# A change to a kernel

A Trainium2 kernel in raw Bass. Each change is traced through the code before it is run; then its result is given, and at the end why.

## The inputs

From the reference program:

~~~python
kernel_name = 'mk_decoder_preln_d1_seqx_r2_241b6b'
~~~

The reference program's inputs, by name, type and shape:

~~~text
x: float32 [8, 224, 512]
ctx_1024: float32 [8, 750, 512]
L0_attn_mask: int32 [2, 1024]
L0_attn_q_w: float32 [512, 512]
L0_attn_q_b: float32 [512]
L0_attn_k_w: float32 [512, 512]
L0_attn_k_b: float32 [512]
L0_attn_v_w: float32 [512, 512]
L0_attn_v_b: float32 [512]
L0_attn_out_w: float32 [512, 512]
L0_attn_out_b: float32 [512]
L0_xattn_Wq: float32 [512, 512]
L0_xattn_bq: float32 [512]
L0_xattn_Wkv: float32 [512, 1024]
L0_xattn_bkv: float32 [1024]
L0_xattn_Wo: float32 [512, 512]
L0_xattn_bo: float32 [512]
L0_ffn_Wr: float32 [8, 512]
L0_ffn_br: float32 [8]
L0_ffn_Wl1: float32 [8, 512, 2048]
L0_ffn_bl1: float32 [8, 2048]
L0_ffn_Wl2: float32 [8, 1024, 512]
L0_ffn_bl2: float32 [8, 512]
L0_ffn_biases_N: float32 [8]
~~~

## The kernel

This version passes the check below. Parts that the changes do not touch are left out, as marked.

~~~python
from contextlib import ExitStack
import numpy as np
import concourse.bass as bass
from concourse import mybir
F32 = mybir.dt.float32
F32R = mybir.dt.float32r
I32 = mybir.dt.int32
U32 = mybir.dt.uint32
ALU = mybir.AluOpType
ACT = mybir.ActivationFunctionType
AX = mybir.AxisListType
P = 128
BANK = 512
B, S, D = 8, 224, 512
CTX = 750
KT = D // P
HEADS, DH = 16, 32
GROUPS = HEADS // 4
QR = S // 2
CR = CTX // 6
TOK = B * S
# ... lines 22 to 24 left out
STEPS = B * GROUPS
DMA = 16
# ... lines 27 to 32 left out
def as_f32(ap):
    return ap.bitcast(F32)
# ... lines 35 to 40 left out
class Core:
# ... lines 42 to 56 left out
    def sb(self, name, shape, dt=F32):
        return self.stack.enter_context(self.nc.sbuf_tensor(name, shape, dt))
    def bank(self, name):
        return self.stack.enter_context(self.nc.psum_tensor(name, [P, BANK], F32))
    def sem(self, name):
        self.sems.append(self.nc.alloc_semaphore(name=name))
        return self.sems[-1]
EXPERTS, HID = 8, 1024
TILES = TOK // QR
STEP_ROWS = P
# ... lines 67 to 75 left out
HCH = 4
HC = HID // HCH
def opening_phase(nc, sems, *, x, ctx, weights, biases, q, k, v, middle, w_raw, xh, k_lin_out, k_hot_out, q_rows_out, first_qk, first_ctx, first_max, ident):
# ... lines 79 to 112 left out
    with Core(nc, sems) as c:
# ... lines 114 to 144 left out
        w_ready = {n: c.sem(f"p_{n}_ready") for n in ("m_wk", "m_wv", "m_wq")}
# ... lines 146 to 149 left out
        bias_loaded = c.sem("p_bias_loaded")
# ... lines 151 to 175 left out
        with nc.Block() as block:
# ... lines 177 to 239 left out
            def _(pool):
# ... lines 241 to 245 left out
                def load_x(ch):
                    if ch >= 2:
                        pool.wait_ge(t_ready, turn_at["h", ch - 2, KT - 1] + 1)
                        pool.sem_inc(turn, 1)
                    pool.dma_start(xh[:, ch % 2, :, :], x[N * ch:N * ch + N, :].rearrange(rows_p, p=QR)).then_inc(x_loaded[ch % 2], DMA)
# ... lines 251 to 286 left out
            def _(pe):
# ... lines 288 to 315 left out
                def turn_h(ch, kk):
                    bank = bank_for_turn("h", ch, kk)
                    for t in range(TT):
                        if kk == 0:
                            pe.wait_ge(h_ready, TT * ch + t + 1)
                        last = pe.transpose(bank[:, QR * t:QR * t + QR], xh[:, ch % 2, t, P * kk:P * kk + P], ident[0:QR, 0:QR])
                    last.then_inc(t_ready, 1)
# ... lines 323 to 428 left out
            def _(dve):
# ... lines 430 to 450 left out
                def moments(ch):
# ... lines 452 to 464 left out
                def hidden(ch):
                    dve.wait_ge(std_done, ch + 1)
                    dve.reciprocal(rstd[:, :], std[:, :]).then_inc(rstd_done, 1)
                    dve.wait_ge(rstd_done, ch + 1)
                    for t in range(TT):
                        row = xh[:, ch % 2, t, :]
                        dve.tensor_scalar(row, row, mv[:, t, 0:1], rstd[:, t:t + 1], ALU.subtract, ALU.mult).then_inc(h_ready, 1)
# ... lines 472 to 560 left out
def middle_phase(nc, sems, *, x, ctx, middle, biases, q1, k1, v1, k2, v2, q2, x1, k_lin, k_hot, q_rows, first, second, part_max, row_max, ident):
# ... lines 562 to 570 left out
    SLOTS = 3
    RING, VR = 3, 2
    NK = S // QR
# ... lines 574 to 594 left out
        for hh in range(4):
# ... lines 596 to 625 left out
    with Core(nc, sems, clears=True) as c:
# ... lines 627 to 634 left out
        out_bias = c.sb("m_out_bias", [P, D])
# ... lines 636 to 641 left out
        prob = c.sb("m_prob", [QR, 4, NK, S])
        prob_sum = c.sb("m_prob_sum", [QR, 4, S])
        k_const, head_row = prob_sum[0:KB, 0, :], prob_sum[0:KB, 1, 0:4]
        o_f = c.sb("m_o_f", [P, S])
        o_split = c.sb("m_o_split", [P, 2, GROUPS, S], F32R)
# ... lines 647 to 659 left out
        or_bank = c.bank("m_or_bank")
# ... lines 661 to 666 left out
        bias_loaded = c.sem("m_bias_loaded")
# ... lines 668 to 687 left out
        pv_done = c.sem("m_pv_done")
        rinv_ready = c.sem("m_rinv_ready")
        of_ready = c.sem("m_of_ready")
        osplit_hi = c.sem("m_osplit_hi")
        osplit_ready = c.sem("m_osplit_ready")
# ... lines 693 to 703 left out
        with nc.Block() as block:
            @block.sync
            def _(sp):
                def load_qk(s):
                    b, g, i = s // GROUPS, s % GROUPS, (s - 1) % SLOTS
                    if s > SLOTS:
                        sp.wait_ge(st_ready, 4 * (s - SLOTS + 1))
                        sp.sem_inc(turn, 1)
                    for r, (q_part, k_part) in enumerate(zip(QUERY_PARTS, KEY_PARTS)):
                        rows = slice(DH * r, DH * r + DH)
                        for tile, dram, part in ((q_at[s], q1, q_part), (k_at[s], k1, k_part)):
                            sp.dma_start(as_f32(tile[rows, :, :]), dram[g, part, :, S * b:S * b + S]
                                         .rearrange("(h p) t -> p h t", p=DH)).then_inc(qk_loaded[i], DMA)
                def load_v(s):
                    b, g, i = s // GROUPS, s % GROUPS, s % SLOTS
                    if s >= SLOTS:
                        sp.wait_ge(pv_done, s - SLOTS + 1)
                        sp.sem_inc(turn, 1)
                    sp.dma_start(v_sb[:, i, :, :], v1[S * b:S * b + S, P * g:P * g + P]
                                 .rearrange(rows2, p=QR)).then_inc(v_loaded[i], DMA)
# ... lines 724 to 798 left out
            def _(pool):
# ... lines 800 to 806 left out
                def load_x(b):
                    if b:
                        pool.wait_ge(t_ready, turn_at["h", b - 1, KT - 1] + 1)
                        pool.sem_inc(turn, 1)
                    pool.dma_start(xh[:, :, :], x[S * b:S * b + S, :].rearrange(rows2, p=QR)).then_inc(x_loaded, DMA)
# ... lines 812 to 815 left out
                def split_o(s):
                    g = s % GROUPS
                    pool.wait_ge(of_ready, s + 1)
                    if s >= GROUPS and g == 0:
                        pool.wait_ge(o_ready, prod_at["out", s // GROUPS - 1, 1] + 1)
                    pool.tensor_copy(o_split[:, 0, g, :], o_f[:, :]).then_inc(osplit_hi, 1)
                    pool.wait_ge(osplit_hi, s + 1)
                    pool.tensor_tensor(o_split[:, 1, g, :], o_f[:, :], as_f32(o_split[:, 0, g, :]), ALU.subtract).then_inc(osplit_ready, 1)
                def sums(s, hh):
                    pool.wait_ge(exp_done, 4 * s + hh + 1)
                    if s:
                        pool.wait_ge(pv_done, s)
                    pool.tensor_tensor(prob_sum[:, hh, :], prob[:, hh, 0, :], prob[:, hh, 1, :], ALU.add).then_inc(sum_done, 1)
# ... lines 829 to 860 left out
            def _(pe):
# ... lines 862 to 890 left out
                def turn_h(b, blocks):
                    pe.wait_ge(h_ready, (b + 1) * 2)
                    for kk in blocks:
                        bank = bank_for_turn("h", b, kk)
                        for t in range(2):
                            last = pe.transpose(bank[:, QR * t:QR * t + QR], xh[:, t, P * kk:P * kk + P], ident[0:QR, 0:QR])
                        last.then_inc(t_ready, 1)
# ... lines 898 to 919 left out
                def project_out(b):
                    pe.wait_ge(osplit_ready, (b + 1) * GROUPS)
                    for t in range(2):
                        bank = bank_for_products("out", b, t)
                        cols = slice(QR * t, QR * t + QR)
                        products(bank[0:QR, :], [(o_split[:, 0, g, cols], o_split[:, 1, g, cols], w_hi["wo"][:, g, :], w_lo["wo"][:, g, :])
                                                 for g in range(GROUPS)]).then_inc(o_ready, 1)
# ... lines 927 to 954 left out
                def values(s):
# ... lines 956 to 958 left out
                    if s:
                        pe.wait_ge(of_ready, s)
# ... lines 961 to 970 left out
                    last.then_inc(pv_done, 1)
# ... lines 972 to 1037 left out
            def _(act):
# ... lines 1039 to 1047 left out
                def exp(s, hh):
                    n = 4 * s + hh
                    act.wait_ge(st_ready, n + 1)
                    act.activation(prob[:, hh, :, :], st_bank[n % 2][0:QR, 0:NK * S].rearrange("p (t q) -> p t q", t=NK), ACT.Exp).then_inc(exp_done, 1)
# ... lines 1052 to 1101 left out
            def _(dve):
                def turned_lo(key, lo, hi, width):
                    n = turn_at[key]
                    dve.wait_ge(thi_ready, split_at[key] + 1)
                    dve.tensor_tensor(lo, t_bank[n % 2][:, 0:width], as_f32(hi), ALU.subtract).then_inc(t_split, 1)
                def unit_done(n):
                    ch, m = unit_of(n)
                    u = prod_at["ctx", ch, m]
                    if m < KT:
                        i = (ch * KT + m) % RING
                        dve.wait_ge(ohi_ready, hi_at["ctx", ch, m] + 1)
                        dve.scalar_tensor_tensor(kt_lo[:, i, :], o_bank[u % 2][:, 0:CN], b_col[:, 0, m:m + 1], as_f32(kt_hi[:, i, :]),
                                                 ALU.add, ALU.subtract).then_inc(o_free, 1)
# ... lines 1115 to 1126 left out
                def normalise(s):
                    dve.wait_ge(pv_done, s + 1)
                    if s:
                        dve.wait_ge(osplit_ready, s)
                    dve.reciprocal(o_f[:, :], or_bank[:, S:2 * S]).then_inc(rinv_ready, 1)
                    dve.wait_ge(rinv_ready, s + 1)
                    dve.tensor_tensor(o_f[:, :], or_bank[:, 0:S], o_f[:, :], ALU.mult).then_inc(of_ready, 1)
                def residual(b):
                    dve.wait_ge(xb_ready, b + 1)
                    if b:
                        dve.wait_ge(x1_stored, b * DMA)
                    for t in range(2):
                        u = prod_at["out", b, t]
                        dve.wait_ge(o_ready, u + 1)
                        dve.tensor_tensor(x_new[:, t, :], o_bank[u % 2][0:QR, :], xh[:, t, :], ALU.add).then_inc(o_free, 1)
                def moments(b):
                    dve.wait_ge(o_free, prod_at["out", b, 1] + 1)
                    for t in range(2):
                        dve.bn_stats(bn[:, t, :], x_new[:, t, :]).then_inc(bn_done, 1)
                    for t in range(2):
                        dve.wait_ge(bn_done, 2 * b + t + 1)
                        dve.bn_aggr(mv[:, t, :], bn[:, t, :]).then_inc(ag_done, 1)
                def hidden(b):
                    dve.wait_ge(std_done, b + 1)
                    dve.reciprocal(rstd[:, :], std[:, :]).then_inc(rstd_done, 1)
                    dve.wait_ge(rstd_done, b + 1)
                    for t in range(2):
                        dve.tensor_scalar(xh[:, t, :], x_new[:, t, :], mv[:, t, 0:1], rstd[:, t:t + 1], ALU.subtract, ALU.mult).then_inc(h_ready, 1)
# ... lines 1155 to 1157 left out
                def queries_lo(b):
                    for m in range(KT):
                        u = prod_at["q", b, m]
                        dve.wait_ge(ohi_ready, hi_at["q", b, m] + 1)
                        dve.scalar_tensor_tensor(qt_lo[:, m, :], o_bank[u % 2][:, 0:S], b_col[:, 1, m:m + 1], as_f32(qt_hi[:, m, :]),
                                                 ALU.add, ALU.subtract).then_inc(o_free, 1)
# ... lines 1164 to 1166 left out
                for s in range(STEPS):
                    if s == 1:
                        dve.wait_ge(bias_loaded, 2 * DMA)
# ... lines 1170 to 1215 left out
def cross_phase(nc, sems, *, q, k, v, x1, k_lin, k_hot, q_rows, first, second, third, w_out, b_out, w_route, b_route, choice_bias, x2, h_out, own_rows, first_h, routing, places, experts, signals, part_max, w1, w2, ident):
    NK, RP = CTX // CR, 3
# ... lines 1218 to 1222 left out
    SLOTS = GROUPS
# ... lines 1224 to 1226 left out
    z, pick, mask, before = routing
    rows, x_row, table, table_sb = places["rows"], places["x_row"], places["table"], places["table_sb"]
    w1_raw, w2_raw, w1_hi, w1_lo = (experts[n] for n in ("w1_raw", "w2_raw", "w1_hi", "w1_lo"))
    w2_hi, xT_hi, xT_lo = experts["w2_hi"], experts["xT_hi"], experts["xT_lo"]
# ... lines 1231 to 1233 left out
    STORING = 25
    def first_units(s):
        return range(RP) if s > 1 else (RP - 1,)
    s_at, st_at = {}, {}
    def note(table, *key):
        table[key] = len(table)
    for hh in range(4):
# ... lines 1241 to 1243 left out
        for hh in range(4):
# ... lines 1245 to 1267 left out
    with Core(nc, sems) as c:
# ... lines 1269 to 1276 left out
        prob = [c.sb("a_prob0", [CR, 4, NK, S])]
        part_sum = [c.sb("a_part_sum0", [CR, 4, 2, S])]
# ... lines 1279 to 1284 left out
        o_f = c.sb("a_o_f", [P, S])
        o_split = c.sb("a_o_split", [P, 2, GROUPS, S], F32R)
        w_raw = rows
        out_bias = c.sb("a_out_bias", [P, D])
# ... lines 1289 to 1291 left out
        wr_raw = c.sb("a_wr_raw", [EXPERTS, D])
        wr_T = c.sb("a_wr_T", [P, KT, EXPERTS])
        r_bias = c.sb("a_r_bias", [QR, EXPERTS])
        c_bias = c.sb("a_c_bias", [QR, EXPERTS])
# ... lines 1296 to 1333 left out
        or_bank = [c.bank(f"a_or_bank{i}") for i in range(2)]
# ... lines 1335 to 1339 left out
        d_ready = c.sem("a_d_ready")
        dlo_ready = c.sem("a_dlo_ready")
# ... lines 1342 to 1347 stand in the diff
        xb_ready = c.sem("a_xb_ready")
        last_xb_ready = c.sem("a_last_xb_ready")
        whi_ready = c.sem("a_whi_ready")
        w_ready = c.sem("a_w_ready")
        s_ready = c.sem("a_s_ready")
        s_free = c.sem("a_s_free")
# ... lines 1354 to 1357 left out
        pv_done = c.sem("a_pv_done")
        rinv_ready = c.sem("a_rinv_ready")
        of_ready = c.sem("a_of_ready")
        osplit_hi = c.sem("a_osplit_hi")
        osplit_ready = c.sem("a_osplit_ready")
# ... lines 1363 to 1377 left out
        w1hi_ready, w1_ready, x_row_ready = signals["w1hi_ready"], signals["w1_ready"], signals["x_row_ready"]
        w2hi_ready, t_ready, xhi_ready, t_free = signals["w2hi_ready"], signals["t_ready"], signals["xhi_ready"], signals["t_free"]
# ... lines 1380 to 1386 stand in the diff
                def load_qk(s):
                    b, g, i = s // GROUPS, s % GROUPS, s % SLOTS
# ... lines 1389 to 1391 left out
                    for r, (q_part, k_part) in enumerate(zip(QUERY_PARTS, KEY_PARTS)):
                        rows = slice(DH * r, DH * r + DH)
                        sp.dma_start(as_f32(q_st[i][rows, :, :]), q[g, q_part, :, S * b:S * b + S]
                                     .rearrange("(h p) t -> p h t", p=DH)).then_inc(qk_loaded[i], DMA)
                        sp.dma_start(as_f32(k_st[i][rows, :, :]), k[g, k_part, :, CTX * b:CTX * b + CTX]
                                     .rearrange("(h p) t -> p h t", p=DH)).then_inc(qk_loaded[i], DMA)
                def load_v(s):
                    b, g, i = s // GROUPS, s % GROUPS, s % SLOTS
                    if s >= SLOTS:
                        sp.wait_ge(pv_done, s - SLOTS + 1)
                        sp.sem_inc(turn, 1)
                    tiles = v[CTX * b:CTX * b + CTX, P * g:P * g + P].rearrange("(t p) d -> p t d", p=CR)
                    for p0, p1 in row_parts(CR):
                        sp.dma_start(v_sb[p0:p1, i, :, :], tiles[p0:p1, :, :]).then_inc(v_loaded[i], DMA)
                def store_x2(b):
                    sp.wait_ge(s_free, s_at["out", b, 1] + 1)
# ... lines 1408 to 1413 left out
                def load_rows(i):
                    sp.dma_start(as_f32(k_st[i][KQ:KD, :, :]), k_lin[i].rearrange("h r c -> r h c")).then_inc(rows_loaded[i], DMA)
                    sp.dma_start(as_f32(k_st[i][KD:KB, :, :]), k_hot).then_inc(rows_loaded[i], DMA)
                    sp.dma_start(as_f32(q_st[i][KQ:KD, :, :]), q_rows).then_inc(rows_loaded[i], DMA)
# ... lines 1418 to 1430 left out
                load_v(0)
                for i in range(LOADED, SLOTS):
# ... lines 1433 to 1451 stand in the diff
                        for own in own_rows:
                            sp.dma_start(own, places["zeros"][:, :]).then_inc(zeros_stored, DMA)
# ... lines 1454 to 1469 left out
            def _(pool):
# ... lines 1471 to 1475 left out
                def load_x(b):
                    if b >= 2:
                        pool.wait_ge(st_ready, st_at["h", b - 2, 1] + 1)
                        pool.wait_ge(h_stored, (b - 1) * DMA)
                        pool.sem_inc(turn, 1)
                    elif b:
                        pool.wait_ge(w_ready, KT)
                        pool.sem_inc(turn, 1)
                    pool.dma_start(xh[b % 2][:, :, :], x1[S * b:S * b + S, :].rearrange(rows2, p=QR)).then_inc(x_loaded, DMA)
                def add_out_bias(b):
# ... lines 1486 to 1496 stand in the diff
                            pool.wait_ge(st_free, st_at["s", s, hh, 2] + 1)
                            pool.wait_ge(sum_done, sums_before(s) + 2 * hh + 1)
                            pool.tensor_tensor(part_sum[w][:, hh, :, :], part_sum[w][:, hh, :, :], prob[w][:, hh, 4:6, :], ALU.add).then_inc(sum_done, 1)
                def split_o(s):
                    g = s % GROUPS
                    pool.wait_ge(of_ready, s + 1)
                    if s >= GROUPS and g == 0:
                        pool.wait_ge(s_ready, s_at["out", s // GROUPS - 1, 1] + 1)
                    pool.tensor_copy(o_split[:, 0, g, :], o_f[:, :]).then_inc(osplit_hi, 1)
                    pool.wait_ge(osplit_hi, s + 1)
                    pool.tensor_tensor(o_split[:, 1, g, :], o_f[:, :], as_f32(o_split[:, 0, g, :]), ALU.subtract).then_inc(osplit_ready, 1)
# ... lines 1508 to 1524 left out
                def store_entries(go, n0, n1):
                    pool.wait_ge(entries_ready, go + 1)
                    if go == 0 and n0 == 0:
                        pool.wait_ge(zeros_stored, 3 * DMA)
                    pool.sem_inc(turn, 1)
                    for t, j in (divmod(n, 2) for n in range(n0, n1)):
                        pool.indirect_dma_start(table, bass.IndirectOffsetOnAxis(ap=place[go][:, j, t:t + 1], axis=0), entry[go][:, j, t, :], None).then_inc(entries_stored, DMA)
# ... lines 1532 to 1548 left out
                then(pool.memset(eps[:, :], EPS))
                then(pool.memset(before[:, 0, :], 0.0))
                pool.sem_inc(const_ready, 1)
# ... lines 1552 to 1580 stand in the diff
                    fetch(st)
            @block.tensor
            def _(pe):
                def s_next(*key):
                    n = s_at[key]
                    if n >= SB:
                        pe.wait_ge(s_free, n - SB + 1)
# ... lines 1588 to 1647 left out
                def values(s):
                    i, w = s % SLOTS, s % 2
                    bank = or_bank[w]
                    pe.wait_ge(st_free, st_at["s", s, 3, 1] + 1)
                    pe.wait_ge(v_loaded[i], (s // SLOTS + 1) * (v_parts * DMA))
                    if s >= 2:
                        pe.wait_ge(of_ready, s - 1)
                    for t in range(NK):
                        if t == 4:
                            pe.wait_ge(st_free, st_at["s", s, 3, 2] + 1)
                        for hh in range(4):
                            pe.matmul(bank[DH * hh:DH * hh + DH, 0:S], v_sb[:, i, t, DH * hh:DH * hh + DH], prob[w][:, hh, t, :],
                                      start=(t == 0), stop=(t == NK - 1), skip_group_check=True)
                    if s + 2 < STEPS:
                        turn_max(s + 2)
# ... lines 1663 to 1679 stand in the diff
                        pe.matmul(bank[0:QR, :], o_split[:, 0, g, cols], w_hi[:, g, :], start=(g == 0), stop=False)
                        pe.matmul(bank[0:QR, :], o_split[:, 0, g, cols], w_lo[:, g, :], start=False, stop=False)
                        last = pe.matmul(bank[0:QR, :], o_split[:, 1, g, cols], w_hi[:, g, :], start=False, stop=(g == GROUPS - 1))
                    if g1 == GROUPS:
# ... lines 1684 to 1693 left out
                def turn_h(b):
                    pe.wait_ge(h_ready, 2 * (b + 1))
                    for half in range(2):
                        bank = st_next("h", b, half)
                        for j in range(2):
                            kk = 2 * half + j
                            for t in range(2):
# ... lines 1701 to 1707 stand in the diff
                    last.then_inc(st_ready, 1)
                def route(b):
                    pe.wait_ge(st_free, st_at["h", b, 1] + 1)
                    if b == 0:
                        pe.wait_ge(st_free, st_at["wr",] + 1)
                    bank = s_next("route", b)
                    for t in range(2):
                        for kk in range(KT):
                            last = pe.matmul(bank[0:QR, EXPERTS * t:EXPERTS * t + EXPERTS], hT[:, kk // 2, kk % 2, QR * t:QR * t + QR], wr_T[:, kk, :],
                                             start=(kk == 0), stop=(kk == KT - 1))
                    last.then_inc(s_ready, 1)
# ... lines 1719 to 1721 left out
                for s in range(-1, STEPS):
                    for hh in range(4):
# ... lines 1724 to 1730 left out
                        if hh % 2 == 0 and batch_at(s, 1) is not None:
                            project_out(batch_at(s, 1), hh // 2)
                        if hh == 3 and batch_at(s, 2) is not None:
                            turn_h(batch_at(s, 2))
                        if hh == 0 and batch_at(s, 3) is not None:
                            route(batch_at(s, 3))
                        if s in GOES and hh == RANKED[s]:
                            ranks(s)
                    if s >= 0:
# ... lines 1740 to 1755 stand in the diff
                    n = st_at["max", s]
                    act.wait_ge(st_ready, n + 1)
                    act.activation(q_st[s % SLOTS][KQ:KB, :, :], st_bank[n % SB][0:8, 0:S].unsqueeze(1).broadcast_to([8, 4, S]),
                                   ACT.Copy, scale=-1.0).then_inc(st_free, 1)
                def exp(s, hh, u):
                    n = st_at["s", s, hh, u]
                    if s >= 2 and hh == 0 and u == 0:
                        act.wait_ge(pv_done, s - 1)
                    act.wait_ge(st_ready, n + 1)
                    act.activation(prob[s % 2][:, hh, 2 * u:2 * u + 2, :], st_bank[n % SB][0:CR, 0:2 * S].rearrange("p (e q) -> p e q", e=2),
                                   ACT.Exp).then_inc(st_free, 1)
                def hidden_copy(b):
                    for half in range(2):
                        n = st_at["h", b, half]
                        act.wait_ge(st_ready, n + 1)
                        act.activation(hT[:, half, :, :], st_bank[n % SB][:, 0:2 * S].rearrange("p (j q) -> p j q", j=2), ACT.Copy).then_inc(st_free, 1)
# ... lines 1772 to 1796 left out
                for s in range(-1, STEPS):
                    for hh in range(4):
# ... lines 1799 to 1816 left out
                        if hh == 3 and batch_at(s, 2) is not None:
                            hidden_copy(batch_at(s, 2))
# ... lines 1819 to 1822 left out
                for q in range(HCH):
                    if q == 2:
                        act.wait_ge(pv_done, STEPS - 1)
                    act.wait_ge(w1_loaded[q], 2 * DMA)
                    act.activation(w1_hi[q][:, :, :, :], w1_raw[:, q, :, :, :], ACT.Copy).then_inc(w1hi_ready, 1)
                act.wait_ge(pv_done, STEPS)
                for q in range(HCH):
# ... lines 1830 to 1838 stand in the diff
                def then(instruction):
                    done[0] += 1
                    instruction.then_inc(chain, 1)
                    dve.wait_ge(chain, done[0])
                def diagonal_rests(g):
                    for hd in range(4 * g, 4 * g + 4, 2):
                        dve.wait_ge(d_ready, hd + 1)
                        dve.tensor_tensor(d_lo[:, hd // 2, :], d_f[:, hd % 4 // 2, :], as_f32(d_hi[:, hd, :]), ALU.subtract).then_inc(dlo_ready, 1)
                def maxima(s, hh):
                    for n in first_units(s):
                        at = s_at["s", s, hh, n]
# ... lines 1850 to 1855 left out
                        dve.tensor_reduce(out, scores, AX.X, ALU.max).then_inc(s_free, 1)
                def row_maxima(s):
                    dve.wait_ge(s_free, s_at["s", s, 3, RP - 1] + 1)
# ... lines 1859 to 1861 left out
                def normalise(s):
                    bank = or_bank[s % 2]
                    dve.wait_ge(pv_done, s + 1)
                    if s:
                        dve.wait_ge(of_ready, s)
                    dve.reciprocal(rinv[:, :], bank[:, S:2 * S]).then_inc(rinv_ready, 1)
                    dve.wait_ge(rinv_ready, s + 1)
                    if s:
                        dve.wait_ge(osplit_ready, s)
                    dve.tensor_tensor(o_f[:, :], bank[:, 0:S], rinv[:, :], ALU.mult).then_inc(of_ready, 1)
                def residual(b, t):
# ... lines 1873 to 1877 left out
                        if b:
                            dve.wait_ge(x2_stored, b * DMA)
# ... lines 1880 to 1890 stand in the diff
                    if 0 in tiles:
                        dve.wait_ge(std_done, b + 1)
                        dve.reciprocal(rstd[:, :], std[:, :]).then_inc(rstd_done, 1)
# ... lines 1894 to 1901 stand in the diff
                def choose(b0, b1, part):
                    t0, n = 2 * b0, 2 * (b1 - b0)
                    tiles = slice(t0, t0 + n)
                    TE = [QR, n, EXPERTS]
                    if part == 0:
                        dve.wait_ge(s_free, s_at["route", b1 - 1] + 1)
                        then(dve.tensor_tensor(zb[:, 0:n, :], z[:, tiles, :], c_bias[:, :].unsqueeze(1).broadcast_to(TE), ALU.add))
# ... lines 1909 to 1911 left out
                    elif part == 1:
# ... lines 1913 to 1915 left out
                    elif part == 2:
                        then(dve.tensor_copy(top_f[:, 0:n, :], top_i[:, 0:n, :]))
                        for j in range(2):
                            last = dve.tensor_tensor(pick[j][:, tiles, :], iota_e[:, 0:n, :], top_f[:, 0:n, j].unsqueeze(2).broadcast_to(TE), ALU.is_equal)
# ... lines 1920 to 1926 left out
                def slots(s, part):
# ... lines 1928 to 1931 left out
                    if part == 0:
# ... lines 1933 to 1938 left out
                        dve.tensor_tensor(row[:, 0:n, :], bank[0:QR, 0:n * EXPERTS].rearrange("p (t e) -> p t e", e=EXPERTS),
                                          places["first_slot"][:, :].unsqueeze(1).broadcast_to(TE), ALU.add).then_inc(s_free, 1)
                        dve.wait_ge(s_free, at + 1)
# ... lines 1942 to 1954 left out
                    else:
                        then(dve.tensor_reduce(zmax[:, 0:n], z[:, t0:t1, :], AX.X, ALU.max))
                        dve.tensor_tensor(zs[:, 0:n, :], z[:, t0:t1, :], zmax[:, 0:n].unsqueeze(2).broadcast_to(TE), ALU.subtract).then_inc(exp_in, 1)
                def weights(s, part):
# ... lines 1959 to 1967 left out
                    elif part in (1, 2):
# ... lines 1969 to 1976 left out
                def split_w1(q):
                    dve.wait_ge(w1hi_ready, q + 1)
                    dve.tensor_tensor(w1_lo[q][:, :, :, :], w1_raw[:, q, :, :, :], as_f32(w1_hi[q][:, :, :, :]), ALU.subtract).then_inc(w1_ready, 1)
# ... lines 1980 to 1983 left out
                row_maxima(0)
                diagonal_rests(2)
# ... lines 1986 to 1993 stand in the diff
                            maxima(s + 2, hh)
                        if s == -1 and hh == 2:
                            diagonal_rests(3)
                        if s == 13:
                            if hh == 0:
                                choose(0, 2, 0)
                                choose(0, 2, 1)
                            elif hh == 2:
                                choose(0, 2, 2)
                                choose(0, 2, 3)
                            elif hh == 3:
                                choose(0, 2, 4)
# ... lines 2006 to 2034 left out
                        if s in (19, 27) and hh:
                            choose((s - 11) // 4, (s - 11) // 4 + 2, hh - 1)
                        if s in (20, 28) and hh < 2:
                            choose((s - 12) // 4, (s - 12) // 4 + 2, hh + 3)
# ... lines 2039 to 2044 left out
                    if 1 <= s < STEPS - 1:
                        normalise(s - 1)
# ... lines 2047 to 2050 left out
                dve.wait_ge(x_loaded, B * DMA)
                dve.wait_ge(sum_done, sums_before(STEPS))
                dve.tensor_tensor(xh[1][:, :, :], xh[1][:, :, :], out_bias[0:QR, :].unsqueeze(1).broadcast_to([QR, 2, D]),
# ... lines 2054 to 2083 stand in the diff
    HT = HC // P
    z, pick, mask, before = routing
    rows, x_row, table, table_sb = places["rows"], places["x_row"], places["table"], places["table_sb"]
    own_row, zeros = places["own_row"], places["zeros"]
    w1_raw, w2_raw, w1_hi, w1_lo = (experts[n] for n in ("w1_raw", "w2_raw", "w1_hi", "w1_lo"))
    w2_hi, xT_hi, xT_lo = experts["w2_hi"], experts["xT_hi"], experts["xT_lo"]
    x_in, y_sb = rows[:, 0:2, :], rows[:, 2:4, :]
    with Core(nc, sems, clears=True) as c:
# ... lines 2092 to 2145 left out
        w2hi_ready, t_ready, xhi_ready, t_free = signals["w2hi_ready"], signals["t_ready"], signals["xhi_ready"], signals["t_free"]
        c.sems += w1_loaded + w2_loaded + x_loaded + [w1hi_ready, w1_ready, x_row_ready, w2hi_ready, t_ready, xhi_ready, t_free]
# ... lines 2148 to 2173 left out
        def load_b1(engine, expert, slot):
            engine.dma_start(b1_row[:, slot, :, :], b1[bass.ds(expert, 1), :].rearrange("o (h n) -> (o h) n", h=2).partition_broadcast(P)).then_inc(b1_loaded[slot], DMA)
        def load_b2(engine, expert, slot):
            engine.dma_start(b2_row[:, slot, :], b2[bass.ds(expert, 1), :].rearrange("o d -> (o d)").partition_broadcast(P)).then_inc(b2_loaded[slot], DMA)
# ... lines 2178 to 2183 left out
        with nc.Block() as block:
# ... lines 2185 to 2240 left out
            def _(pe):
                def turn(st, slot, uses):
                    pe.wait_ge(x_loaded[slot], uses * DMA)
                    pe.wait_ge(t_free, st + 1)
# ... lines 2245 to 2247 left out
                def up(st, q, slot):
                    pe.wait_ge(w1_ready, st * HCH + q + HCH + 1)
                    pe.wait_ge(u_free, st * HCH + q + 1)
                    if q == 0:
                        pe.wait_ge(t_free, st + 3)
# ... lines 2253 to 2298 left out
            def _(act):
                def turn(st, slot):
                    act.wait_ge(t_ready, st + 2)
                    act.activation(xT_hi[:, slot, :, :], t_bank[slot][:, :].rearrange("p (k n) -> p k n", k=KT), ACT.Copy).then_inc(xhi_ready, 1)
# ... lines 2303 to 2310 left out
                def split_w1(st, q):
                    act.wait_ge(w1_loaded[q], (st + 1) * (2 * DMA))
                    act.wait_ge(up_ready, st * HCH + q + 1)
                    act.activation(w1_hi[q][:, :, :, :], w1_raw[:, q, :, :, :], ACT.Copy).then_inc(w1hi_ready, 1)
# ... lines 2315 to 2373 left out
            def _(pool):
                def split_w2(st, q):
                    pool.wait_ge(w2hi_ready, st * HCH + q + 1)
                    pool.tensor_tensor(w2_lo[:, q, :, :], w2_raw[:, q, :, :], as_f32(w2_hi[:, q, :, :]),
                                       ALU.subtract).then_inc(w2_ready, 1)
# ... lines 2379 to 2456 left out
            def _(dve):
                def turn(st, slot):
                    dve.wait_ge(xhi_ready, st + 1)
                    dve.tensor_tensor(xT_lo[:, slot, :, :], t_bank[slot][:, :].rearrange("p (k n) -> p k n", k=KT),
                                      as_f32(xT_hi[:, slot, :, :]), ALU.subtract).then_inc(t_free, 1)
                def split_w1(st, q):
                    dve.wait_ge(w1hi_ready, st * HCH + q + 1)
                    dve.tensor_tensor(w1_lo[q][:, :, :, :], w1_raw[:, q, :, :, :], as_f32(w1_hi[q][:, :, :, :]),
                                      ALU.subtract).then_inc(w1_ready, 1)
# ... lines 2466 to 2475 left out
                def gated_lo(st, q):
                    dve.wait_ge(ghi_ready, st * HCH + q + 1)
                    dve.tensor_tensor(g_lo[:, q % 2, :, :], g_bank[q % 2][:, 0:HC].rearrange("p (t n) -> p t n", t=HT),
                                      as_f32(g_hi[:, q % 2, :, :]), ALU.subtract).then_inc(glo_ready, 1)
# ... lines 2480 to 2483 left out
                def split_w2(q):
                    dve.wait_ge(w2hi_ready, q + 1)
                    dve.tensor_tensor(w2_lo[:, q, :, :], w2_raw[:, q, :, :], as_f32(w2_hi[:, q, :, :]), ALU.subtract).then_inc(w2_ready, 1)
# ... lines 2487 to 2511 left out
                dve.sem_inc(t_free, 2)
# ... lines 2513 to 2523 left out
                def less_max():
                    then(dve.tensor_reduce(zmax[:, :], z[:, FIRST_TILES:TILES, :], AX.X, ALU.max))
                    dve.tensor_tensor(zs[:, :, :], z[:, FIRST_TILES:TILES, :], over_e(zmax[:, :]), ALU.subtract).then_inc(exp_in, 1)
# ... lines 2527 to 2579 left out
                begun_steps()
                multiply(0, 0)
                spots()
# ... lines 2583 to 2588 stand in the diff
                    quarter(0, 0, 0, q, None)
                    if q == 0:
                        weights()
# ... lines 2592 to 2598 left out
def build(nc, d, out):
# ... lines 2600 to 2603 left out
    q1, k1, q2 = (scratch(n, [GROUPS, 2, P, TOK]) for n in ("q1", "k1", "q2"))
    k2, v2 = scratch("k2", [GROUPS, 2, P, B * CTX]), scratch("v2", [B * CTX, D])
# ... lines 2606 to 2610 left out
    with Lasting() as sems:
        ident = sems.enter_context(nc.sbuf_tensor("ident", [P, P], F32))
        constants(nc, sems, ident)
        routing = (sems.enter_context(nc.sbuf_tensor("r_z", [QR, TILES, EXPERTS], F32)),
                   [sems.enter_context(nc.sbuf_tensor(f"r_pick{j}", [QR, TILES, EXPERTS], F32)) for j in range(2)],
                   sems.enter_context(nc.sbuf_tensor("r_mask", [QR, TILES, EXPERTS], F32)),
                   sems.enter_context(nc.sbuf_tensor("r_before", [QR, TILES + 1, EXPERTS], F32)))
        row_max = sems.enter_context(nc.sbuf_tensor("m_row_max", [QR, 2, 4], F32))
        part_max = sems.enter_context(nc.sbuf_tensor("part_max", [QR, 2, 4, 2, 2], F32))
        with ExitStack() as three:
# ... lines 2621 to 2648 left out
            with ExitStack() as split:
# ... lines 2650 to 2652 left out
                w2_hi = split.enter_context(nc.sbuf_tensor("e_w2_hi", [P, HCH, HC // P, D], F32R))
                xT_hi, xT_lo = (split.enter_context(nc.sbuf_tensor(f"e_xT_{part}", [P, 2, KT, P], F32R)) for part in ("hi", "lo"))
            experts = {"w1_raw": w1_raw, "w2_raw": w2_raw, "w1_hi": w1_hi, "w1_lo": w1_lo, "w2_hi": w2_hi, "xT_hi": xT_hi, "xT_lo": xT_lo}
            sem = lambda name: nc.alloc_semaphore(name=name)
            signals = {"w1_loaded": [sem(f"e_w1_loaded{q}") for q in range(HCH)], "w2_loaded": [sem(f"e_w2_loaded{q}") for q in range(HCH)],
                       "x_loaded": [sem(f"e_x_loaded{i}") for i in range(2)], "w1hi_ready": sem("e_w1hi_ready"),
                       "w1_ready": sem("e_w1_ready"), "x_row_ready": sem("e_x_row_ready"),
                       "w2hi_ready": sem("e_w2hi_ready"), "t_ready": sem("e_t_ready"), "xhi_ready": sem("e_xhi_ready"), "t_free": sem("e_t_free")}
            cross_phase(nc, sems, q=q2, k=k2, v=v2, x1=x1, part_max=part_max, k_lin=k_lin, k_hot=k_hot, q_rows=q_rows, first=first, second=second, third=third, w_out=d[c + "Wo"], b_out=d[c + "bo"],
                        w_route=d[f + "Wr"], b_route=d[f + "br"], choice_bias=d[f + "biases_N"], x2=out[STEP_ROWS:STEP_ROWS + TOK, :], h_out=h[STEP_ROWS:STEP_ROWS + TOK, :],
# ... lines 2663 to 2678 left out
~~~

## The check

Each version is built for the chip and then run in the instruction-level simulator with its race detector on. The run must end, and the outputs must be finite and agree with the reference within bounds. A version can fail by a data race, a semaphore race, a deadlock, NaN or inf, wrong values, a read of memory that it has not written, or a refusal by the build. The simulator fills memory that was never written with NaN and refuses most reads of bytes that still belong to an earlier tile.

## Change 1, to the kernel above

~~~diff
--- before.py
+++ after.py
@@ -1342,6 +1342,7 @@
         qk_loaded = [c.sem(f"a_qk_loaded{i}") for i in range(SLOTS)]
         v_loaded = [c.sem(f"a_v_loaded{i}") for i in range(SLOTS)]
         w_loaded = c.sem("a_w_loaded")
+        wr_loaded = c.sem("a_wr_loaded")
         small_loaded = c.sem("a_small_loaded")
         bias_loaded = c.sem("a_bias_loaded")
         x_loaded = c.sem("a_x_loaded")
@@ -1380,7 +1381,7 @@
         def batch_at(s, phase):
             return (s - 4 - phase) // 4 if s >= 4 + phase and s % 4 == phase else None
         def sums_before(s):
-            return 4 * s + 4 * min(s, STORING)
+            return 4 * min(s, STEPS - 1) + 4 * min(s, STORING)
         with nc.Block() as block:
             @block.sync
             def _(sp):
@@ -1433,19 +1434,21 @@
                     load_rows(i)
                     load_qk(i)
                     load_v(i - 1)
-                sp.dma_start(r_bias[:, :], b_route.partition_broadcast(QR)).then_inc(small_loaded, DMA)
-                sp.dma_start(c_bias[:, :], choice_bias.partition_broadcast(QR)).then_inc(small_loaded, DMA)
-                sp.dma_start(wr_raw[:, :], w_route).then_inc(small_loaded, DMA)
-                load_qk(SLOTS)
-                load_v(SLOTS - 1)
+                for s in (SLOTS, SLOTS + 1):
+                    load_qk(s)
+                    load_v(s - 1)
+                sp.dma_start(wr_raw[:, :], w_route).then_inc(wr_loaded, DMA)
                 sp.dma_start(w_raw[:, :, :], w_out.rearrange("(k p) n -> p k n", p=P)).then_inc(w_loaded, DMA)
-                sp.dma_start(out_bias[:, :], b_out.partition_broadcast(P)).then_inc(bias_loaded, DMA)
-                for s in range(STEPS):
-                    if s + SLOTS < STEPS and s:
+                for s in range(2, STEPS):
+                    if s + SLOTS < STEPS:
                         load_qk(s + SLOTS)
                         load_v(s + SLOTS - 1)
                     elif s + SLOTS == STEPS:
                         load_v(STEPS - 1)
+                    if s == 2:
+                        sp.dma_start(out_bias[:, :], b_out.partition_broadcast(P)).then_inc(bias_loaded, DMA)
+                        sp.dma_start(r_bias[:, :], b_route.partition_broadcast(QR)).then_inc(small_loaded, DMA)
+                        sp.dma_start(c_bias[:, :], choice_bias.partition_broadcast(QR)).then_inc(small_loaded, DMA)
                     if s == SLOTS:
                         sp.wait_ge(zeros_ready, 1)
                         sp.sem_inc(turn, 1)
@@ -1486,11 +1489,11 @@
                     pool.wait_ge(x_loaded, (b + 1) * DMA)
                     pool.tensor_tensor(xh[b % 2][:, :, :], xh[b % 2][:, :, :], out_bias[0:QR, :].unsqueeze(1).broadcast_to([QR, 2, D]),
                                        ALU.add).then_inc(xb_ready, 1)
-                def sums(s):
+                def sums(s, heads=range(4)):
                     w = s % 2
-                    if s >= 2:
+                    if s >= 2 and 0 in heads:
                         pool.wait_ge(pv_done, s - 1)
-                    for hh in range(4):
+                    for hh in heads:
                         pool.wait_ge(st_free, st_at["s", s, hh, 1] + 1)
                         pool.tensor_tensor(part_sum[w][:, hh, :, :], prob[w][:, hh, 0:2, :], prob[w][:, hh, 2:4, :], ALU.add).then_inc(sum_done, 1)
                         if s < STORING:
@@ -1552,29 +1555,31 @@
                 place_constants()
                 sums(0)
                 for s in range(STEPS):
-                    if s + 1 < STEPS:
-                        sums(s + 1)
-                    if s == STORING + 4:
-                        store_entries(1, 0, 2)
-                    if s:
+                    if s >= 4 and s % 4 == 0:
+                        sums(s + 1, range(0, 2))
                         split_o(s - 1)
+                        sums(s + 1, range(2, 4))
+                    else:
+                        if s + 1 < STEPS - 1:
+                            sums(s + 1)
+                        if s == STORING + 4:
+                            store_entries(1, 0, 2)
+                        if s == STEPS - 2:
+                            store_entries(1, 2, 8)
+                        if 0 < s < STEPS - 1:
+                            split_o(s - 1)
                     if s == 2:
                         load_x(0)
-                    if s == 3:
+                    if s == 4:
+                        load_x(1)
                         pool.wait_ge(bias_loaded, DMA)
                         add_out_bias(0)
-                    if s == 4:
-                        load_x(1)
                     if batch_at(s, 2) is not None and batch_at(s, 2) + 2 < B:
                         load_x(batch_at(s, 2) + 2)
                     if batch_at(s, 1) is not None and batch_at(s, 1) + 2 < B:
                         add_out_bias(batch_at(s, 1) + 1)
                     if STORING <= s < STORING + 4:
                         store_entries(0, 4 * (s - STORING), 4 * (s - STORING) + 4)
-                    if s == STEPS - 2:
-                        store_entries(1, 2, 7)
-                store_entries(1, 7, 8)
-                split_o(STEPS - 1)
                 pool.drain()
                 pool.wait_ge(h_stored, FIRST_TILES // 2 * DMA)
                 for st in range(2):
@@ -1663,17 +1668,21 @@
                     pe.wait_ge(sum_done, sums_before(s + 1))
                     if s == 0:
                         pe.wait_ge(const_ready, 1)
-                    tiles = [(part_sum, 0), (part_sum, 1)] if s < STORING else [(prob, 4), (prob, 5), (part_sum, 0), (part_sum, 1)]
+                    if s < STORING:
+                        tiles = [(part_sum, 0), (part_sum, 1)]
+                    elif s < STEPS - 1:
+                        tiles = [(prob, 4), (prob, 5), (part_sum, 0), (part_sum, 1)]
+                    else:
+                        tiles = [(prob, t) for t in range(NK)]
                     for weights, t in tiles:
                         for hh in range(4):
                             last = pe.matmul(bank[DH * hh:DH * hh + DH, S:2 * S], ones[:, :], weights[w][:, hh, t, :],
                                              start=False, stop=((weights, t) == tiles[-1]), skip_group_check=True)
                     last.then_inc(pv_done, 1)
                 def project_out(b, t, g0=0, g1=GROUPS):
-                    if t == 0:
-                        pe.wait_ge(osplit_ready, GROUPS * b + g1)
-                        if b == 0:
-                            pe.wait_ge(w_ready, KT)
+                    pe.wait_ge(osplit_ready, GROUPS * b + g1)
+                    if b == 0 and t == 0:
+                        pe.wait_ge(w_ready, KT)
                     bank = s_next("out", b, t) if g0 == 0 else s_bank[s_at["out", b, t] % SB]
                     cols = slice(QR * t, QR * t + QR)
                     for g in range(g0, g1):
@@ -1701,7 +1710,7 @@
                                 last = pe.transpose(bank[:, S * j + QR * t:S * j + QR * t + QR], xh[b % 2][:, t, P * kk:P * kk + P], ident[0:QR, 0:QR])
                         last.then_inc(st_ready, 1)
                 def turn_wr():
-                    pe.wait_ge(small_loaded, 3 * DMA)
+                    pe.wait_ge(wr_loaded, DMA)
                     bank = st_next("wr")
                     for kk in range(KT):
                         last = pe.transpose(bank[:, EXPERTS * kk:EXPERTS * kk + EXPERTS], wr_raw[:, P * kk:P * kk + P], ident[0:EXPERTS, 0:EXPERTS])
@@ -1740,16 +1749,17 @@
                         values(s)
                     else:
                         turn_max(1)
-                for t in range(2):
-                    project_out(B - 1, t, 0, GROUPS - 1)
-                for t in range(2):
-                    project_out(B - 1, t, GROUPS - 1, GROUPS)
-                turn_h(B - 1)
-                route(B - 1)
+                project_out(B - 1, 0, 0, GROUPS - 1)
+                project_out(B - 1, 1, 0, GROUPS - 2)
+                project_out(B - 1, 0, GROUPS - 1, GROUPS)
+                project_out(B - 1, 1, GROUPS - 2, GROUPS)
+                pe.wait_ge(of_ready, STEPS)
                 pe.wait_ge(row_loaded[0], DMA)
                 for kk in range(KT):
                     last = pe.transpose(or_bank[1][:, P * kk:P * kk + P], rows[:, 0, P * kk:P * kk + P], ident[:, :])
                 last.then_inc(t_ready, 1)
+                turn_h(B - 1)
+                route(B - 1)
             @block.scalar
             def _(act):
                 def query_rows(s):
@@ -1830,9 +1840,9 @@
                     act.wait_ge(w2_loaded[q], DMA)
                     act.activation(w2_hi[:, q, :, :], w2_raw[:, q, :, :], ACT.Copy).then_inc(w2hi_ready, 1)
                 root(B - 1)
-                hidden_copy(B - 1)
                 act.wait_ge(t_ready, 1)
                 act.activation(xT_hi[:, 0, :, :], or_bank[1][:, :].rearrange("p (k n) -> p k n", k=KT), ACT.Copy).then_inc(xhi_ready, 1)
+                hidden_copy(B - 1)
             @block.vector
             def _(dve):
                 done = [0]
@@ -1880,11 +1890,11 @@
                     at = s_at["out", b, t]
                     dve.wait_ge(s_ready, at + 1)
                     dve.tensor_tensor(x_new[:, t, :], s_bank[at % SB][0:QR, :], xh[b % 2][:, t, :], ALU.add).then_inc(s_free, 1)
-                def moments(b):
-                    dve.wait_ge(s_free, s_at["out", b, 1] + 1)
-                    for t in range(2):
+                def moments(b, tiles=(0, 1)):
+                    dve.wait_ge(s_free, s_at["out", b, tiles[-1]] + 1)
+                    for t in tiles:
                         dve.bn_stats(bn[:, t, :], x_new[:, t, :]).then_inc(bn_done, 1)
-                    for t in range(2):
+                    for t in tiles:
                         dve.wait_ge(bn_done, 2 * b + t + 1)
                         dve.bn_aggr(mv[:, t, :], bn[:, t, :]).then_inc(ag_done, 1)
                 def hidden(b, tiles=(0, 1)):
@@ -1894,8 +1904,15 @@
                         dve.wait_ge(rstd_done, b + 1)
                     for t in tiles:
                         dve.tensor_scalar(xh[b % 2][:, t, :], x_new[:, t, :], mv[:, t, 0:1], rstd[:, t:t + 1], ALU.subtract, ALU.mult).then_inc(h_ready, 1)
+                def split_o(s):
+                    dve.wait_ge(of_ready, s + 1)
+                    dve.tensor_copy(o_split[:, 0, s % GROUPS, :], o_f[:, :]).then_inc(osplit_hi, 1)
+                    dve.wait_ge(osplit_hi, s + 1)
+                    dve.tensor_tensor(o_split[:, 1, s % GROUPS, :], o_f[:, :], as_f32(o_split[:, 0, s % GROUPS, :]), ALU.subtract).then_inc(osplit_ready, 1)
                 def scores_done(b):
                     at = s_at["route", b]
+                    if b == 0:
+                        dve.wait_ge(small_loaded, 2 * DMA)
                     dve.wait_ge(s_ready, at + 1)
                     dve.tensor_tensor(z[:, 2 * b:2 * b + 2, :], s_bank[at % SB][0:QR, 0:2 * EXPERTS].rearrange("p (t e) -> p t e", t=2),
                                       r_bias[:, :].unsqueeze(1).broadcast_to([QR, 2, EXPERTS]), ALU.add).then_inc(s_free, 1)
@@ -1986,8 +2003,6 @@
                 for s in range(-1, STEPS):
                     for hh in range(4):
                         if s == 3:
-                            if hh == 0:
-                                dve.wait_ge(small_loaded, 3 * DMA)
                             dve.wait_ge(whi_ready, hh + 1)
                             dve.tensor_tensor(w_lo[:, hh, :], w_raw[:, hh, :], as_f32(w_hi[:, hh, :]), ALU.subtract).then_inc(w_ready, 1)
                         if s + 2 < STEPS:
@@ -2054,30 +2069,30 @@
                                   ALU.add).then_inc(last_xb_ready, 1)
                 dve.sem_inc(w1_ready, HCH)
                 split_w1(0)
-                dve.wait_ge(pv_done, STEPS - 1)
-                split_w1(1)
                 normalise(STEPS - 2)
-                normalise(STEPS - 1)
-                scores_done(B - 2)
-                for part in range(5):
-                    choose(B - 2, B - 1, part)
-                for t in range(2):
-                    residual(B - 1, t)
-                moments(B - 1)
-                hidden(B - 1)
+                split_o(STEPS - 2)
                 dve.wait_ge(table_loaded, DMA)
                 dve.tensor_tensor(table_sb[:, 0:FIRST_STEPS, 0], table_sb[:, 0:FIRST_STEPS, 0],
                                   places["own_row"][:, :].broadcast_to([P, FIRST_STEPS]), ALU.add).then_inc(rows_ready, 1)
                 dve.wait_ge(rows_ready, 1)
                 for st in range(2):
                     dve.tensor_copy(x_row[:, st:st + 1], table_sb[:, st, 0:1]).then_inc(x_row_ready, 1)
-                for q in range(2, HCH):
-                    split_w1(q)
+                split_w1(1)
+                normalise(STEPS - 1)
+                split_o(STEPS - 1)
+                scores_done(B - 2)
+                for part in range(5):
+                    choose(B - 2, B - 1, part)
+                for t in range(2):
+                    residual(B - 1, t)
+                    moments(B - 1, (t,))
+                hidden(B - 1)
+                dve.wait_ge(xhi_ready, 1)
+                dve.tensor_tensor(xT_lo[:, 0, :, :], or_bank[1][:, :].rearrange("p (k n) -> p k n", k=KT), as_f32(xT_hi[:, 0, :, :]), ALU.subtract).then_inc(t_free, 1)
+                split_w1(2)
                 scores_done(B - 1)
                 for part in range(5):
                     choose(B - 1, B, part)
-                dve.wait_ge(xhi_ready, 1)
-                dve.tensor_tensor(xT_lo[:, 0, :, :], or_bank[1][:, :].rearrange("p (k n) -> p k n", k=KT), as_f32(xT_hi[:, 0, :, :]), ALU.subtract).then_inc(t_free, 1)
 def moe_phase(nc, sems, *, routing, places, experts, signals, h, w1, w2, b1, b2, ident, out):
     N = TILES - FIRST_TILES
     TE = [QR, N, EXPERTS]
@@ -2583,6 +2598,7 @@
                 add_bias(0, 1, 0, 1)
                 gated_lo(0, 0)
                 multiply(0, 1)
+                split_w1(0, HCH - 1)
                 slots()
                 split_w2(1)
                 for q in range(HCH):
~~~

### Trace

1. The hunks in order.
 - New semaphore `a_wr_loaded`.
 - `sums_before` is capped at `STEPS - 1`.
 - The sync queue loads `r_bias` and `c_bias` later, and `wr_raw` counts on `wr_loaded`.
 - `sums` takes heads.
 - Pool loop: sums and `split_o` are reordered, `load_x(1)` and `add_out_bias(0)` move, and the last two `split_o` and the tail stores move.
 - PE: `values(31)` reads all of `prob`; `project_out` waits for both t; the tail is reordered around `or_bank[1]`.
 - ACT: `hidden_copy(B-1)` goes last.
 - DVE: `moments` by tile, a DVE `split_o`, the `small_loaded` wait moves, and the tail is reordered.
 - MoE phase: `split_w1(0, 3)` is added.

2. Sum counts. STEPS = 8 * 4 = 32, STORING = 25. Pool now runs sums for steps 0 to 30: at s=4, 8, ..., 28 by halves, otherwise `if s + 1 < STEPS - 1`. Increments are 4*31 + 4*25 = 224. `sums_before(32)` = 4*31 + 4*25 = 224, and `sums_before(31)` is also 224. PE at step 31 and DVE before `xh[1]` both wait for a reachable value. Inside one `sums` call the wait `sums_before(s) + 2 * hh + 1` still fits: for heads 2 and 3 the earlier heads have added 4. The skipped `pv_done` wait for heads 2,3 was made by the same engine for heads 0,1. Closed.

3. `values(31)` reads `prob[1]` tiles 0 to 5. Are all heads written? PE waited `st_at["s", 31, 3, 1]` and, at t == 4, `st_at["s", 31, 3, 2]`. It has already used every tile as the moving operand of the value matmuls. The ones matmuls follow these waits. Closed.

4. Sync queue. `scores_done(0)` now waits `small_loaded` at 2*DMA, the total of the two remaining DMAs, and reads `r_bias` only afterwards. `choose` at s=13 reads `c_bias` later on DVE. `turn_wr` waits `wr_loaded` at DMA, one DMA alone. `out_bias` is issued in trip s=2, after `load_v(5)`, which waits `pv_done` at 2. Pool needs it at s=4, so no cycle appears. Closed.

5. Pool loop, first trips.
 - Old order: s=2 `load_x(0)`; s=3 `add_out_bias(0)`; s=4 `load_x(1)`; s=5 `add_out_bias(1)` (batch_at(5,1)=0); s=6 `load_x(2)`.
 - New order: s=2 `load_x(0)`; s=3 nothing; s=4 `load_x(1)`, the `bias_loaded` wait, `add_out_bias(0)`; s=5 `add_out_bias(1)`.
 Both loads do `.then_inc(x_loaded, DMA)` on the single `a_x_loaded`. `add_out_bias(b)` does `pool.wait_ge(x_loaded, (b + 1) * DMA)`, so b=0 waits for 16.

6. Question: is `load_x(0)` known to have landed when `load_x(1)` is issued? `load_x(1)` takes the `elif b` branch: `pool.wait_ge(w_ready, KT)`, then `sem_inc(turn, 1)`. `w_ready` is incremented by DVE at s=3 after `w_lo`, gated by `whi_ready`; that chain concerns `w_raw`, not `xh[0]`. Pool's waits at s=3 and in the s=4 sums and `split_o(3)` concern `st_free`, `sum_done`, `pv_done`, `of_ready` and `osplit_hi`. The other printed wait on `x_loaded` is DVE's `B * DMA` at the end. No printed line observes 16 before the second DMA is issued.

7. So at `x_loaded >= 16` two DMAs can be in flight on one semaphore. Does the shared queue order them? The Trainium skill's page "DMA: Bandwidth & Descriptors" says no: the engines each post +1, nothing orders DMAs across the 16 engines, and with two in flight on one semaphore the threshold for the first can be met by early completions of the second. Some increments from `load_x(1)` can therefore meet the wait meant for `load_x(0)`, and the following tensor_tensor on `xh[0]` loses its guarantee.

8. Does the old code have that shape elsewhere? The later trips are s=9 `add_out_bias(2)` (wait 48), s=10 `load_x(3)`, and so on to s=25 `add_out_bias(6)`, s=26 `load_x(7)`. Before each `load_x(b+1)`, Pool has waited `(b + 1) * DMA`, so one load is in flight at a time. Other streams use a semaphore per slot (`qk_loaded[i]`, `v_loaded[i]`, the opening phase's `x_loaded[ch % 2]`). Only the pair 0 and 1 is broken, and by this change. The finding stands.

9. The moved splits. Pool does `split_o` for 0 to 29 (`0 < s < STEPS - 1`, plus the s%4 branch); DVE does 30 and 31. Could two engines' `osplit_hi` increments mix? `normalise(30)` waits `osplit_ready` at 30, which Pool reaches only after `osplit_hi` at 30. DVE then adds the 31st and 32nd and waits for each. For o_split slots g=2,3, the readers of batch 6 finished before Pool's `split_o(28)`, which waited `s_ready` for ("out", 6, 1). Closed.

10. PE tail. `project_out(7, 0, 0, 3)` waits 31; `(7, 1, 0, 2)` waits 30; the last parts wait 32. DVE supplies 31 and 32 without needing PE's output. `scores_done(6)` comes before `residual(7, t)` on DVE, matching `route(6)` before the outs in `s_at`. PE's transpose into `or_bank[1]` waits `of_ready` at 32, after `normalise(31)` has read the bank. It also needs `row_loaded[0]`, and DVE's `x_row_ready` now comes before `normalise(31)`, so no cycle shows there. The table-load lines are left out.

11. DVE tail. `moments(7, (0,))` waits s_free for out 0, then `bn_done` at 15; t=1 waits 16. `xT_lo` follows `xhi_ready` at 1; ACT does that copy after `root(7)`, whose inputs come from the moments, already issued. The removed `pv_done` wait at 31 before `split_w1(1)` is replaced by the one in `normalise(30)`. `w1_ready` becomes 4+3 = 7, and `split_w1(0, 3)` in the MoE phase makes 8, which `up(0, 3)` waits for. No cycle appears in the printed lines.

12. Weighing. Counts, splits and tails close. The fault found is the `x_loaded` wait for 16 with two loads outstanding at Pool s=4, which the missing order exposes whatever the timing. It is an ambiguous semaphore wait first, with the unordered use of `xh[0]` its consequence. The forecast is a semaphore race.

Verdict before the run: it fails with a semaphore race (chance of passing: 14 in 100).

### Result

The version failed with a semaphore race.

~~~text
SemaphoreRace: Pool (I-9613) waits for semaphore $140 a_x_loaded >= 16, which can be met by Pool (I-9557) (incremented it to 16) and also by Pool (I-9610) (incremented it to 32): on hardware the wait may pass after either.
~~~

## Trying a fix

Steps 5 to 7 found this fault. The wait for `a_x_loaded` >= 16 (I-9613) is in `add_out_bias(0)`; I-9557 is `load_x(0)`, and I-9610 is `load_x(1)`, issued before that wait at s == 4. The repair must make the wait precede the second load.

~~~diff
--- before.py
+++ after.py
@@ -1572,7 +1572,7 @@
                         load_x(0)
                     if s == 4:
-                        load_x(1)
                         pool.wait_ge(bias_loaded, DMA)
                         add_out_bias(0)
+                        load_x(1)
                     if batch_at(s, 2) is not None and batch_at(s, 2) + 2 < B:
                         load_x(batch_at(s, 2) + 2)
~~~

Pool now passes the wait for 16 before it issues `load_x(1)`, so that increment is ordered after the wait. `add_out_bias(1)` still finds 32 at s=5. Neither `bias_loaded` nor `x_loaded` at 16 depends on the second load, so no cycle is added and no count changes. The remaining risk is a fault hidden behind this one, in the reordered tail or in the moved `split_w1(0, HCH - 1)`, whose surroundings are partly left out. Chance of passing: 80 in 100.

The patched version passed the check.

The pass confirms that the message's fault is gone with the other hunks kept; it tests none of them alone, and the patched version was not run on a chip. The patch cures the fault: 16 can now come from the first load alone. It gives up issuing `load_x(1)` ahead of the `bias_loaded` wait and `add_out_bias(0)`. The "must" before the patch is too strict: a semaphore for each of the two `xh` buffers, or a first wait for 32, would also remove the ambiguity. The wait itself stays at s=4, where the change put it.

## Why change 1 failed

The deciding rule comes from the Trainium skill's page "DMA: Bandwidth & Descriptors": with two DMAs in flight on one semaphore, a wait for less than their total does not show that the first has landed. Before the change, `add_out_bias(0)` at s=3 made its wait ahead of the second load.

A chip could be harmed: part of `xh[0]` may not have landed when it is read. Stale data in this kernel on a chip: not run.

The trace in hindsight. Step 6 decided it, with the order from step 5 and the rule from step 7. Step 8 is false in "Other streams use a semaphore per slot": the middle phase's `load_x(b)` puts every batch on a single `x_loaded`, into a single `xh`. Its finding about loads 0 and 1 does not depend on that. Step 10 is false in "without needing PE's output": `normalise(30)` and `normalise(31)` wait on `pv_done` and read the banks that PE fills in `values`. Those matmuls stand before the tail in PE's queue, so the waits for 31 and 32 still make no cycle. Step 10 also rested on left-out lines for the order in `s_at` and for the table load. The patched version keeps the other hunks and passed, so the simulator met no fault in the sums, split and tail changes of steps 2, 3, 9, 10 and 11, taken together.

To carry over. When a change moves a DMA issue or its consumer within one queue's loop, check each wait on a semaphore shared by successive loads. A load that the wait does not count must be ordered after the wait, or after the increments that the wait counts. A gate on some other semaphore gives that order only if it is itself ordered after the earlier load's completion, and here `w_ready` is not.
